# A change to a kernel

A Trainium2 kernel in raw Bass. Each change is traced through the code before it is run; then its result is given, and at the end why.

## The inputs

From the reference program:

~~~python
kernel_name = 'mk_gnn_resnorm_d4_gnn_r32_8fe7c4'
~~~

The reference program's inputs, by name, type and shape:

~~~text
x: float32 [64, 768]
src: int32 [2112]
dst: int32 [2112]
edge_type_3: int32 [2112]
edge_type_8: int32 [2112]
L0_gnn_query_embs: float32 [8, 64, 768]
L0_gnn_W_rel1: float32 [3, 768, 768]
L0_gnn_W_root1: float32 [768, 768]
L0_gnn_b1: float32 [768]
L0_gnn_W_rel2: float32 [3, 768, 768]
L0_gnn_W_root2: float32 [768, 768]
L0_gnn_b2: float32 [768]
L0_gnn_Wg: float32 [768, 1536]
L0_gnn_bg: float32 [768]
L0_gnn_Wq: float32 [768, 1536]
L0_gnn_bq: float32 [768]
L1_gnn_W1: float32 [768, 768]
L1_gnn_b1: float32 [768]
L1_gnn_W2: float32 [768, 768]
L1_gnn_b2: float32 [768]
L2_gnn_W1: float32 [768, 768]
L2_gnn_att_src1: float32 [768]
L2_gnn_att_dst1: float32 [768]
L2_gnn_b1: float32 [768]
L2_gnn_W2: float32 [768, 768]
L2_gnn_att_src2: float32 [768]
L2_gnn_att_dst2: float32 [768]
L2_gnn_b2: float32 [768]
L3_gnn_W1: float32 [8, 768, 768]
L3_gnn_root1: float32 [768, 768]
L3_gnn_b1: float32 [768]
L3_gnn_W2: float32 [8, 768, 768]
L3_gnn_root2: float32 [768, 768]
L3_gnn_b2: float32 [768]
~~~

## The kernel

This version passes the check below. Parts that the changes do not touch are left out, as marked.

~~~python
from contextlib import ExitStack
import concourse.bass as bass
import numpy as np
from concourse import mybir
F32 = mybir.dt.float32
BF16 = mybir.dt.bfloat16
I32 = mybir.dt.int32
ALU = mybir.AluOpType
ACT = mybir.ActivationFunctionType
AX = mybir.AxisListType
P = 128
N = 64
D = 768
HD = D // 2
KC = D // P
E = 2112
FULL = E // P
REST = E - FULL * P
ET = FULL + 1
B, L = 8, 64
NB = N // B
TILES = N // 2
EPS = 1e-5
SLOPE = 0.2
R3, R8 = 3, 8
MAT = KC * D
FAR = 3e38
NAMES = (["rel1_0", "rel1_1", "rel1_2", "root1", "rel2_0", "rel2_1", "rel2_2", "root2",
          "Wg_h", "Wg_q", "Wq_h", "Wq_q", "gcn1", "gcn2", "gat1", "gat2"]
         + [f"r8a_{r}" for r in range(R8)] + ["r8a_root"] + [f"r8b_{r}" for r in range(R8)] + ["r8b_root"])
LOADS = (["Q", "Wg_q", "rel1_0", "rel1_1", "rel1_2", "root1", "Wg_h", "Wq_h", "Wq_q",
          "rel2_0", "rel2_1", "rel2_2", "root2", "Wg_h", "Wq_h", "Wq_q", "gcn1", "gcn2", "gat1", "gat2"]
         + [f"r8a_{r}" for r in range(R8)] + ["r8a_root"] + [f"r8b_{r}" for r in range(R8)] + ["r8b_root"])
GB = 3
WGQ_PARTS = 3
FIRST_SLOTS = 5
GATE_SLOTS = 3
ALL_SLOTS = FIRST_SLOTS + GATE_SLOTS + 1
WIDE_FROM = LOADS.index("gat2")
BIAS = ["L0_b1", "L0_b2", "L0_bq", "L1_b1", "L1_b2", "L2_b1", "L2_b2", "L3_b1", "L3_b2", "L0_bg"]
C_EYE = 0
C_SUM = C_EYE + N
C_AVG = C_SUM + 2 * N - 2
C_DIF = C_AVG + P
C_PAIR = C_DIF + P
C_MEAN = C_PAIR + P
C_ONE = C_MEAN + P
C_ID = C_ONE + P
C_END = C_ID + P
Q_TILES = TILES // B
S_EYE = 0
S_SEL = S_EYE + P
S_GATHER = S_SEL + Q_TILES * P
G_WIDTH = P + 2 * NB
S_END = S_GATHER + 4 * G_WIDTH
BF16_ONE = 0x3F80
def constants():
# ... lines 58 to 64 left out
    c[:, C_DIF:C_DIF + P] = np.eye(P, dtype=np.float32) - same / 2
    c[:, C_PAIR:C_PAIR + P] = same
    c[:, C_MEAN:C_MEAN + P] = same / D
    c[:, C_ONE:C_ONE + P] = 1
    c[:, C_ID:C_ID + P] = np.eye(P, dtype=np.float32)
    return c
def bf16_constants():
    s = np.zeros((P, S_END), np.uint16)
    one = np.uint16(BF16_ONE)
    p = np.arange(P)
    s[:, S_EYE:S_EYE + P][p[:, None] % N == p[None, :] % N] = one
    for k in range(Q_TILES):
        for i in range(2):
            col = S_SEL + k * P + i * N
            s[np.arange(N), col + np.arange(N)] = one
            for part in range(3):
                s[N + NB * part + 2 * k + i, col:col + N] = one
    for g in range(2):
        for h in range(2):
            col = S_GATHER + (2 * g + h) * G_WIDTH + 2 * NB
            for j in range(4):
                for n in range(NB):
                    s[h * N + (4 * g + j) * NB + n, col + 32 * j + n] = one
    return s
def bias_picks():
    c = np.zeros((len(BIAS), len(BIAS) * N), np.float32)
    for i in range(len(BIAS)):
        c[i, i * N:(i + 1) * N] = 1
    return c
def ring():
    slots, held, uses, out = [], {}, {}, []
    for i in range(len(LOADS)):
        if i < WIDE_FROM:
            s = i % FIRST_SLOTS
        elif i < WIDE_FROM + ALL_SLOTS - FIRST_SLOTS:
            s = FIRST_SLOTS + i - WIDE_FROM
        else:
            s = slots[i - ALL_SLOTS]
        slots.append(s)
        uses[s] = uses.get(s, 0) + (i >= 2)
        out.append((s, uses[s], held.get(s)))
        held[s] = i
    return out
RING = ring()
KEEP_START = 14
KEEP_ALPHA, KEEP_NORM, KEEP_NORM_BIAS, KEEP_PARTS, KEEP_EXP, KEEP_RELU = 8, 4, 1, 4, 13, 2
CHUNKS = [h * KC // 2 + k for k in range(KC // 2) for h in range(2)]
VAR_AT = 3
LATE = 2
FIRST, LAST = slice(0, P), slice(P, HD)
TURNS = ["rgcn1", "g1_h", "g1_q", "rgcn2", "g2_h", "g2_q", "gcn1", "gcn2", "gat1", "gat2", "r8a", "r8a_x", "r8b"]
CONVS = ["rgcn1", "rgcn2", "gcn1", "gcn2", "gat1", "gat2", "r8a", "r8b"]
def build(nc, x, edges, edges_rest, consts, consts16, picks, biases, query_t, query, att, weights, out):
    with ExitStack() as ctx:
        def sb(name, shape, dt=F32):
            return ctx.enter_context(nc.sbuf_tensor(name, shape, dt))
        def sem(name):
            return ctx.enter_context(nc.semaphore(name))
        def sems(what, names):
            return {n: sem(f"{what}_{n}") for n in names}
        ps_t = ctx.enter_context(nc.psum_tensor("ps_t", [P, 2, 512], F32))
        ps_xa = ctx.enter_context(nc.psum_tensor("ps_xa", [P, 2, 512], F32))
        ps_x, ps_acc = ps_xa[:, 0, :], ps_xa[:, 1, :]
        ps_g = ctx.enter_context(nc.psum_tensor("ps_g", [P, 4, 512], F32))
        ps_qi = ps_t[:, :, 0:HD // 2]
        ps_s = ps_t[:, 1, :]
        acc, acc2 = ps_acc[:, 0:HD], ps_t[:, 0, 0:HD]
        acc_alpha = ps_x[:, 0:HD]
        keep = ps_g[:, 3, 0:HD]
        def early_ps(turn):
            return (ps_acc if turn.endswith("_q") else ps_x)[:, 0:LATE * N]
        def late_ps(turn):
            return (ps_t[:, 1, :] if turn in ("rgcn1", "r8a_x") else ps_g[:, 3, :])[:, 0:(KC - LATE) * N]
        w_ring = sb("w_ring", [P, FIRST_SLOTS, MAT])
        gatebuf = sb("gatebuf", [P, GATE_SLOTS, MAT])
        flat = gatebuf[:, :, :].rearrange("p a b -> p (a b)")
        by_batch = flat.rearrange("p (g s i f) -> p g s i f", g=GATE_SLOTS, s=2, i=GB)
        by_batch16 = flat.bitcast(BF16).rearrange("p (g s i f) -> p g s i f", g=GATE_SLOTS, s=2, i=GB)
        def q_rows(b):
            return by_batch[:, b // GB, 0, b % GB, :]
        def qg_hm(b):
            return by_batch16[:, b // GB, 1, b % GB, 0:D]
        def lows(b):
            return by_batch16[:, b // GB, 1, b % GB, D:2 * D]
        work = sb("work", [P, 4 * HD + MAT])
        y_s = work[:, 0:4 * HD].rearrange("p (s h f) -> p s h f", s=2, h=2)
        att_s = work[:, 4 * D:6 * D].rearrange("p (t f) -> p t f", t=2)
        prod = work[:, 6 * D:8 * D].rearrange("p (t f) -> p t f", t=2)
        hot8 = work[:, 0:ET * R8 * N // 2].bitcast(BF16).rearrange("p (t k) -> p t k", t=ET)
        hot3 = flat[:, 0:ET * R3 * N // 2].bitcast(BF16).rearrange("p (t k) -> p t k", t=ET)
        att_rows = sb("att_rows", [P, 4, HD])
        hot_src = att_rows[:, :, :].rearrange("p a b -> p (a b)")[:, 0:ET * P // 2].bitcast(BF16).rearrange("p (t k) -> p t k", t=ET)
        cst = sb("cst", [P, C_END])
        cst16 = sb("cst16", [P, S_END], mybir.dt.uint16)
        bias_sel = sb("bias_sel", [len(BIAS), len(BIAS) * N])
        bias_rows = sb("bias_rows", [len(BIAS), D])
        iota = flat[:, MAT:MAT + R8 * N]
        iota_i = flat[:, MAT + R8 * N:MAT + 2 * R8 * N].bitcast(I32)
        edges_i = sb("edges_i", [P, 4, FULL], I32)
        rest_i = sb("rest_i", [REST, 4], I32)
        edges_f = sb("edges_f", [P, 4, ET])
        keys = sb("keys", [P, 2, ET])
        a3 = sb("a3", [P, 3, N])
        a8 = sb("a8", [P, R8 * N])
        cnt8 = work[:, ET * R8 * N // 2:ET * R8 * N // 2 + R8 * N]
        c_sd = sb("c_sd", [P, 2, N])
        c_ds = sb("c_ds", [P, N])
        far = sb("far", [P, N])
        mask = sb("mask", [P, N])
        dinv_row = sb("dinv_row", [P, N])
        dinv_col = sb("dinv_col", [P, 1])
        deg = sb("deg", [P, 1])
        xs = {n: sb(f"x_{n}", [P, HD]) for n in ("in", "a", "b", "y")}
        cnt3, raw3 = xs["b"][:, 0:R3 * N], xs["b"][:, R3 * N:2 * R3 * N]
        x_low = sb("x_low", [P, HD])
        parts = by_batch16[:, GATE_SLOTS - 1, 0, GB - 1, :]
        high = parts[:, 0:2 * HD].rearrange("p (t f) -> p t f", t=2)
        mid, low = parts[:, 2 * HD:3 * HD], parts[:, 3 * HD:4 * HD]
        th = x_low
        qi = sb("qi", [P, HD])
        alpha = xs["b"]
        warm = x_low[:, :].bitcast(BF16)
        xt = sb("xt", [P, KC * N])
# ... lines 188 to 199 left out
        def bias_pick(i):
            return bias_sel[:, i * N:(i + 1) * N]
        bits = cst16[:, :].bitcast(BF16)
        eye_b = bits[:, S_EYE:S_EYE + P]
        def sel(k):
            return bits[0:N + 32, S_SEL + k * P:S_SEL + (k + 1) * P]
        def gather(g, h, part):
            at = S_GATHER + (2 * g + h) * G_WIDTH + 2 * NB - NB * part
            return bits[:, at:at + P]
        def last_of(name):
            return {"hg_g1": 7, "al_g1": 9, "hg_g2": 14, "al_g2": 16, "gcn1": 17, "gcn2": 18, "gat1": 19, "gat2": 20}[name]
        first_load = {"rgcn1": 2, "rgcn2": 9, "r8a": 20, "r8b": 20 + R8 + 1}
        def slot(i):
            s = RING[i][0]
            if s == ALL_SLOTS - 1:
                return work[:, 4 * HD:]
            return w_ring[:, s, :] if s < FIRST_SLOTS else gatebuf[:, s - FIRST_SLOTS, :]
        def gathered_rows(b):
            return (lows(b)[N:N + 32, :].rearrange("p (h f) -> p h f", h=2),
                    (ps_t if b < 4 else ps_g[:, 2:4, :])[32 * (b % 4):32 * (b % 4) + 32, :, 0:HD])
        def qi_quarter(h, group, part):
            q = 2 * h + part
            r = h * N + 32 * group
            return qi[r:r + 32, part * HD // 2:(part + 1) * HD // 2], ps_qi[32 * q:32 * q + 32, group, :]
        const_in, edges_in, x_in, bias_in, att_in = (sem(n) for n in ("const_in", "edges_in", "x_in", "bias_in", "att_in"))
        query_in = [sem(f"query_in_{g}") for g in range(GATE_SLOTS)]
# ... lines 226 to 238 left out
        const16_in = sem("const16_in")
        state = sems("state", CONVS[1:])
        xt_done, xt_early, xt_late = sem("xt_done"), sem("xt_early"), sem("xt_late")
        relational = ["rgcn1", "rgcn2", "r8a", "r8b"]
        y_done, y_v, y_a, y_used, summed = (sems(n, relational) for n in ("y_done", "y_v", "y_a", "y_used", "summed"))
        gates = ["g1", "g2"]
        h_ready, hg_high, hg_split = (sems(n, gates) for n in ("h_ready", "hg_high", "hg_split"))
        gathered, rows_v, rows_a = (sems(n, gates) for n in ("gathered", "rows_v", "rows_a"))
        qi_v, qi_a = sems("qi_v", gates), sems("qi_a", gates)
        tile_sum, tile_sig, tile_prod, tile_red = (sems(n, gates) for n in ("tile_sum", "tile_sig", "tile_prod", "tile_red"))
        tanh_done, al_done = (sems(n, gates) for n in ("tanh_done", "al_done"))
        sum_ready, mean_ps, square_ready, square_ps, var_ready, rstd_ready = (
            sem(n) for n in ("sum_ready", "mean_ps", "square_ready", "square_ps", "var_ready", "rstd_ready"))
# ... lines 252 to 262 left out
        def _(sp):
            sp.dma_start(edges_i[:, :, :], edges).then_inc(edges_in, 16)
            sp.dma_start(rest_i[:, :], edges_rest).then_inc(edges_in, 16)
            def load(i):
                s, _, before = RING[i]
                if before is not None:
                    sp.wait_ge(used, before + 1)
                sp.dma_start(slot(i), weights[NAMES.index(LOADS[i])]).then_inc(loaded[s], 16)
# ... lines 271 to 283 left out
            for h in range(2):
                sp.dma_start(xs["in"][h * N:(h + 1) * N, :], x[:, h * HD:(h + 1) * HD]).then_inc(x_in, 16)
            for i in range(2, FIRST_SLOTS):
                load(i)
            sp.wait_ge(counts3, 1)
            sp.wait_ge(hot8_ready, 2)
            for g, first in enumerate(range(0, B, GB)):
                n = min(GB, B - first)
                sp.dma_start(by_batch[0:N, g, 0, 0:n, :], query[:, first:first + n, :]).then_inc(query_in[g], 16)
# ... lines 293 to 302 left out
            for h in range(2):
                sp.dma_start(out[:, h * HD:(h + 1) * HD], xs["y"][h * N:(h + 1) * N, :]).then_inc(out_done, 16)
            sp.wait_ge(out_done, 32)
        @block.gpsimd
# ... lines 307 to 324 left out
        def _(pe):
            mm = nc.tensor.matmul
            def weights_of(i):
                pe.wait_ge(loaded[RING[i][0]], 16 * RING[i][1])
                return slot(i).rearrange("p (c n) -> p c n", c=KC)
            def bias(name, to):
                i = BIAS.index(name)
                for h in range(2):
                    mm(to[h * N:(h + 1) * N, :], bias_pick(i), bias_rows[:, h * HD:(h + 1) * HD],
                       start=True, stop=False)
            def keep_clock(n):
                for _ in range(n):
                    mm(keep, eye_b, bits[:, 0:HD], start=True, stop=True)
            def step_w(i, lhs, start, stop, to, chunks=range(KC), turn=None):
                w = weights_of(i)
                for k in chunks:
                    if turn and k in (0, LATE):
                        pe.wait_ge(xt_late if k else xt_early, TURNS.index(turn) + 1)
                    for h in range(2):
                        ins = mm(to[h * N:(h + 1) * N, :], lhs[:, k * N:(k + 1) * N], w[:, CHUNKS[k], h * HD:(h + 1) * HD],
                                 start=start and k == 0, stop=stop and k == KC - 1)
                if k == KC - 1:
                    ins.then_inc(used, 1)
            def transposed(src, rhs, turn, *ready):
                for k in range(KC // 2):
                    if k < 2:
                        for s, before in ready:
                            pe.wait_ge(s, before + k + 1)
                    dst = early_ps(turn)[:, k * P:(k + 1) * P] if 2 * k < LATE else late_ps(turn)[:, (2 * k - LATE) * N:(2 * k + 2 - LATE) * N]
                    if rhs is None:
                        ins = nc.tensor.transpose(dst, src[:, k * P:(k + 1) * P], identity)
                    else:
                        ins = mm(dst, src[:, k * P:(k + 1) * P], rhs, start=True, stop=True)
                    if 2 * k + 2 in (LATE, KC):
                        ins.then_inc(xt_done, 1)
# ... lines 360 to 391 left out
            mm(ps_x[:, 0:N], c_sd[0:N, :, :].rearrange("p a n -> p (a n)"), eye[0:N, :], start=True, stop=True)
            mm(ps_x[:, N:2 * N], one[0:N, :], c_sd[0:N, 0, :], start=True, stop=True).then_inc(cds_ps, 1)
            for k in range(3):
                query_block(1, k)
# ... lines 396 to 404 left out
            pe.wait_ge(a8_copied, 1)
            mm(ps_acc[:, :], one[0:N, :], a8[0:N, :], start=True, stop=True).then_inc(cnt8_ps, 1)
            pe.wait_ge(bias_in, 32)
            bias("L0_b1", acc2)
            def gcn1(load):
                transposed(xs["y"], None, "gcn1", (state["gcn1"], 0))
                step_w(load, xt, True, False, acc, range(VAR_AT), "gcn1")
                variance(0)
                step_w(load, xt, False, True, acc, range(VAR_AT, KC), "gcn1")
                pe.wait_ge(gcn_copied, 1)
                for h in range(2):
                    ins = mm(acc2[h * N:(h + 1) * N, :], al_t[:, h, :], y_s[:, 0, 0, :], start=False, stop=True)
                ins.then_inc(gcn_summed, 1)
            def gcn2(load):
                transposed(xs["a"], al_t[:, :, :].rearrange("p h n -> p (h n)"), "gcn2", (state["gcn2"], 0))
                step_w(load, xt, False, True, acc, turn="gcn2")
            def conv(name, load, src, adj, odd, rels, to):
# ... lines 422 to 425 left out
                def times_w(p):
# ... lines 427 to 430 left out
                    for h in range(2):
                        for k in range(KC):
                            if p == 0 and h == 0 and k in (0, LATE):
                                pe.wait_ge(xt_late if k else xt_early, TURNS.index(name) + 1)
                            for r in range(2):
                                ins = mm(ps_g[r * N:(r + 1) * N, 2 * (p % 2) + h, 0:HD], xt[:, k * N:(k + 1) * N],
                                         ws[r][:, CHUNKS[k], h * HD:(h + 1) * HD], start=k == 0, stop=k == KC - 1)
                        ins.then_inc(*((used, 2) if h else (y_done[name], 1)))
                        if name == "r8a" and p == 0 and h == 0:
                            variance(2)
                def times_a(p):
                    pe.wait_ge(y_v[name], p + 1)
                    if p < pairs:
                        pe.wait_ge(y_a[name], p + 1)
                    for h in range(2):
                        rhs = y_s[:, p % 2, h, :] if p < pairs else y_s[:, p % 2, 0, :]
                        ins = mm(to[h * N:(h + 1) * N, :], adj(p) if p < pairs else odd(h), rhs,
                                 start=False, stop=p == steps - 1)
                    ins.then_inc(summed[name] if p == steps - 1 else y_used[name], 1)
                for p in range(pairs):
                    times_w(p)
                    if name == "r8a" and p == 1:
                        pe.wait_ge(x_ready, 3)
                        transposed(xs["in"], None, "r8a_x")
                    if p:
                        times_a(p - 1)
# ... lines 457 to 459 left out
                if name == "r8a":
                    step_w(load + rels, qit, False, False, to, turn="r8a_x")
                else:
                    step_w(load + rels, xt, False, False, to)
                times_a(steps - 1)
            def gate(g, load):
                if g == "g1":
                    pe.wait_ge(a8_ready, 2)
                bias("L0_bg", acc)
                transposed(xs["a"], None, f"{g}_h", (h_ready[g], 0))
                step_w(load, xt, False, True, acc, turn=f"{g}_h")
                def alpha_of_h(chunks):
                    step_w(load + 1, xt, False, False, acc_alpha, chunks)
                bias("L0_bq", acc_alpha)
                alpha_of_h(range(0, 2))
                pe.wait_ge(const16_in, 16)
                for i in range(2):
                    for h in range(2):
                        for part, src in enumerate((high[:, 0, :], mid, low)):
                            if i == 0 and h == 0:
                                pe.wait_ge(*((hg_high[g], 1), (hg_split[g], 1), (hg_split[g], 2))[part])
                            ins = mm((ps_t[:, h, 0:HD] if i == 0 else ps_g[:, 2 + h, 0:HD]), gather(i, h, part), src,
                                     start=part == 0, stop=part == 2)
                    ins.then_inc(gathered[g], 1)
                pe.wait_ge(qg_split, B)
                pe.wait_ge(qg_placed, 4 * B)
                def add(t):
                    b = t // Q_TILES
                    if t % Q_TILES == 0:
                        pe.wait_ge(rows_a[g] if b % 2 else rows_v[g], b // 2 + 1)
                    if t >= 2:
                        pe.wait_ge(tile_sig[g], t - 1)
                    if t == 1:
                        alpha_of_h(range(2, 4))
                        pe.wait_ge(rows_v[g], B // 2)
                        pe.wait_ge(rows_a[g], B // 2)
                    for h in range(2):
                        dst = ps_g[:, 2 * (t % 2) + h, 0:HD]
                        mm(dst, eye_b, qg_hm(b)[:, h * HD:(h + 1) * HD], start=True, stop=False)
                        ins = mm(dst, sel(t % Q_TILES), lows(b)[0:N + 32, h * HD:(h + 1) * HD], start=False, stop=True)
                    ins.then_inc(tile_sum[g], 1)
                def reduce(t):
                    pe.wait_ge(tile_prod[g], t + 1)
                    if t == 0:
                        pe.wait_ge(rows_v[g], 2)
                        pe.wait_ge(rows_a[g], 2)
                    half = TILES // 2
                    w0 = C_SUM + N - 2 - 2 * (t % half)
                    for q in range(4):
                        ins = mm(ps_qi[32 * q:32 * q + 32, t // half, :], cst[:, w0:w0 + 32],
                                 prod[:, t % 2, q * HD // 2:(q + 1) * HD // 2],
                                 start=t % half == 0, stop=t % half == half - 1)
                    ins.then_inc(tile_red[g], 1)
                for t in range(TILES + 2):
                    if t < TILES:
                        add(t)
                    if t >= 2:
                        reduce(t - 2)
                    if t == TILES:
                        alpha_of_h(range(4, KC))
                pe.wait_ge(qi_v[g], 2)
                pe.wait_ge(qi_a[g], 2)
                bias("L0_b2" if g == "g1" else "L1_b1", acc2)
                transposed(qi, None, f"{g}_q", (qi_v[g], 2), (qi_a[g], 2))
                step_w(load + 2, qit, False, True, acc_alpha, turn=f"{g}_q")
            def mean(n):
                pe.wait_ge(sum_ready, n + 1)
                mm(ps_s[:, 0:1], cst[:, C_MEAN:C_MEAN + P], st[:, 0:1], start=True, stop=True).then_inc(mean_ps, 1)
            def variance(n):
                pe.wait_ge(square_ready, n + 1)
                mm(ps_s[:, 1:2], cst[:, C_MEAN:C_MEAN + P], st[:, 1:2], start=True, stop=True).then_inc(square_ps, 1)
            def last_norm():
                pe.wait_ge(mv_ready, 1)
                mm(ps_s[:, 0:2], cst[:, C_AVG:C_AVG + P], mv[:, :], start=True, stop=True)
                mm(ps_s[:, 2:3], cst[:, C_DIF:C_DIF + P], mv[:, 0:1], start=True, stop=True).then_inc(mv_ps, 1)
            def attend(name):
                pe.wait_ge(diag_ready[name], 1)
                mm(ps_s[:, 0:N], one, diag[:, :], start=True, stop=True)
                pe.wait_ge(terms[name], 3 if name == "gat1" else 2)
                mm(ps_s[:, N:N + 1], cst[:, C_PAIR:C_PAIR + P], st[:, 6:7] if name == "gat1" else a_part[:, 1:2], start=True, stop=True).then_inc(logits_ps[name], 1)
                keep_clock(KEEP_EXP)
                pe.wait_ge(alpha_ready[name], 1)
                mm(ps_x[:, 0:N], e_t[0:N, 3:5, :].rearrange("p a n -> p (a n)"), eye[0:N, :],
                   start=True, stop=True).then_inc(alphat_ps[name], 1)
                pe.wait_ge(alphat_ready[name], 2)
# ... lines 545 to 548 left out
                if name == "gat1":
                    keep_clock(KEEP_RELU)
            def pair3(p):
                return a3[:, 0, :]
            def odd3(h):
                return a3[:, 1 + h, :]
            def pair8(p):
                return a8[:, 2 * p * N:(2 * p + 1) * N]
            load = 2
            pe.wait_ge(a3_zeros, 2)
            pe.wait_ge(qg_read, B)
            conv("rgcn1", load, xs["in"], pair3, odd3, R3, acc2)
            gate("g1", load + 4)
            load += 7
            keep_clock(KEEP_ALPHA)
            conv("rgcn2", load, xs["b"], pair3, odd3, R3, acc2)
            gate("g2", load + 4)
            load += 7
            keep_clock(KEEP_ALPHA + KEEP_NORM)
            mean(0)
            keep_clock(KEEP_NORM)
            gcn1(load)
            bias("L1_b2", acc)
            gcn2(load + 1)
            keep_clock(KEEP_NORM)
            mean(1)
            keep_clock(KEEP_NORM)
            for k, name in enumerate(gats):
                src = xs["y"] if k == 0 else xs["a"]
                transposed(src, None, name, (state[name], 0))
                step_w(load + 2 + k, xt, True, False, acc2, range(VAR_AT), name)
                if k == 0:
                    variance(1)
                step_w(load + 2 + k, xt, False, True, acc2, range(VAR_AT, KC), name)
                bias(f"L2_b{k + 1}", acc)
                keep_clock(KEEP_PARTS)
                attend(name)
            bias("L3_b1", acc2)
            keep_clock(KEEP_NORM_BIAS)
            mean(2)
            bias("L3_b2", acc)
            load += 4
            conv("r8a", load, xs["y"], pair8, None, R8, acc2)
            mm(acc, identity, xs["in"][:, :], start=False, stop=False)
            conv("r8b", load + 1 + R8, xs["a"], pair8, None, R8, acc)
            last_norm()
        @block.scalar
        def _(act):
            copy = nc.scalar.copy
            def t_copy(turn, to=xt):
                act.wait_ge(xt_done, 2 * TURNS.index(turn) + 2)
                copy(to[:, LATE * N:], late_ps(turn)).then_inc(xt_late, 1)
            act.wait_ge(power_set, 1)
            nc.scalar.activation(table[:, :], power[:, 0:1], ACT.Sigmoid)
            for m in range(B):
                if m == B - 1:
                    t_copy("rgcn1")
                if m < B - 1:
                    act.wait_ge(qg_ps, m + 1)
                else:
                    act.wait_ge(used, 2)
                if m >= 2:
                    act.wait_ge(qg_split, m - 1)
                copy(high[:, m % 2, :], ps_g[:, m % 4, 0:HD]).then_inc(qg_high, 1)
                h, k = m // (B // 2), m % (B // 2)
                cols = slice(h * HD, (h + 1) * HD)
                act.wait_ge(qg_high, m + 1)
                for hh in range(2):
                    r = slice(hh * N, (hh + 1) * N)
                    copy(qg_hm(2 * k + hh)[r, cols], high[r, m % 2, :]).then_inc(qg_placed, 1)
                act.wait_ge(qg_mid, m + 1)
                for hh in range(2):
                    r, other = slice(hh * N, (hh + 1) * N), slice((1 - hh) * N, (2 - hh) * N)
                    copy(qg_hm(2 * k + hh)[other, cols], mid[r, :]).then_inc(qg_placed, 1)
            def y_copy(name, rels):
                for p in range(rels // 2):
                    act.wait_ge(used, first_load[name] + 2 * p + 2)
                    if p >= 2:
                        act.wait_ge(y_used[name], p - 1)
                    dst, src = y_s[:, p % 2, 1, :], ps_g[:, 2 * (p % 2) + 1, 0:HD]
                    if name == "r8a":
                        act.wait_ge(rstd_ready, 3)
                        nc.scalar.activation(dst, src, ACT.Copy, scale=st[:, 4:5]).then_inc(y_a[name], 1)
                    else:
                        copy(dst, src).then_inc(y_a[name], 1)
                    if name == "r8a" and p == 1:
                        t_copy("r8a_x", qit)
            def double_query(g):
                act.wait_ge(query_in[g], 16)
                n = min(GB, B - g * GB)
                copy(by_batch[N:P, g, 0, 0:n, :], by_batch[0:N, g, 0, 0:n, :]).then_inc(query_doubled, 1)
            def gate(g):
                def gate_sums(group):
                    act.wait_ge(tile_red[g], (group + 1) * TILES // 2)
                    for part in range(2):
                        copy(*qi_quarter(1, group, part)).then_inc(qi_a[g], 1)
                t_copy(f"{g}_h")
                act.wait_ge(used, last_of(f"hg_{g}"))
                copy(high[:, 0, :], acc).then_inc(hg_high[g], 1)
                for b in range(1, B, 2):
                    act.wait_ge(gathered[g], b // 4 + 1)
                    copy(*gathered_rows(b)).then_inc(rows_a[g], 1)
                for t in range(TILES):
                    if t == TILES // 2 + 3:
                        gate_sums(0)
                    act.wait_ge(tile_sum[g], t + 1)
                    if t >= 2:
                        act.wait_ge(tile_prod[g], t - 1)
                    nc.scalar.activation(att_s[:, t % 2, :].rearrange("p (h f) -> p h f", h=2),
                                         ps_g[:, 2 * (t % 2):2 * (t % 2) + 2, 0:HD], ACT.Sigmoid).then_inc(tile_sig[g], 1)
                gate_sums(1)
                act.wait_ge(qi_v[g], 4)
                act.wait_ge(qi_a[g], 4)
                nc.scalar.activation(th[:, :], qi[:, :], ACT.Tanh).then_inc(tanh_done[g], 1)
                t_copy(f"{g}_q", qit)
                act.wait_ge(used, last_of(f"al_{g}"))
                nc.scalar.activation(alpha[:, :], acc_alpha, ACT.Sigmoid).then_inc(al_done[g], 1)
            double_query(0)
            double_query(1)
            y_copy("rgcn1", R3)
            double_query(2)
            gate("g1")
            t_copy("rgcn2")
            y_copy("rgcn2", R3)
            gate("g2")
            t_copy("gcn1")
            t_copy("gcn2")
            for name in gats:
                t_copy(name)
                act.wait_ge(exp_in[name], 1)
                nc.scalar.activation(e_t[:, 1, :], e_t[:, 0, :], ACT.Exp, bias=st[:, 7:8], scale=-1.0).then_inc(exp_done[name], 1)
                act.wait_ge(alphat_ps[name], 1)
                copy(al_t[N:P, 1, :], ps_x[N:P, 0:N]).then_inc(alphat_ready[name], 1)
            t_copy("r8a")
            y_copy("r8a", R8)
            t_copy("r8b")
            y_copy("r8b", R8)
        @block.vector
        def _(dve):
            v = nc.vector
            made = [0]
            def link(ins):
                made[0] += 1
                ins.then_inc(vec, 1)
                dve.wait_ge(vec, made[0])
            def tell(ins, s, value=1):
                ins.then_inc(s, 1)
                dve.wait_ge(s, value)
            f_src, f_dst, f_t3, f_t8 = (edges_f[:, k, :] for k in range(4))
            v.memset(warm, 0.0).then_inc(warm_set, 1)
            v.memset(edges_f[REST:P, :, FULL], -1.0)
            dve.wait_ge(edges_in, 32)
            v.tensor_copy(edges_f[0:REST, :, FULL], rest_i[:, :])
            link(v.tensor_copy(edges_f[:, :, 0:FULL], edges_i[:, :, :]))
            dve.wait_ge(iota_made, 1)
            link(v.tensor_copy(iota, iota_i))
            link(v.scalar_tensor_tensor(out=keys[:, 0, :], in0=f_t3, scalar=float(N), in1=f_dst, op0=ALU.mult, op1=ALU.add))
            link(v.scalar_tensor_tensor(out=keys[:, 1, :], in0=f_t8, scalar=float(N), in1=f_dst, op0=ALU.mult, op1=ALU.add))
            v.tensor_tensor(hot_src[:, :, :].rearrange("p t (a n) -> p t a n", a=2),
                            f_src.unsqueeze(2).unsqueeze(3).to_broadcast([P, ET, 2, N]),
                            iota[:, 0:N].unsqueeze(1).unsqueeze(1).to_broadcast([P, ET, 2, N]),
                            ALU.is_equal).then_inc(hot3_ready, 1)
# ... lines 711 to 713 left out
            def split_block(m):
                h, k = m // (B // 2), m % (B // 2)
                cols = slice(h * HD, (h + 1) * HD)
                dve.wait_ge(qg_high, m + 1)
                hi = high[:, m % 2, :]
# ... lines 719 to 721 left out
                tell(v.tensor_copy(mid[:, :], x_low[:, :]), qg_mid, m + 1)
                link(v.tensor_tensor(low[:, :], x_low[:, :], mid[:, :], ALU.subtract))
                for hh in range(2):
                    ins = v.tensor_copy(lows(2 * k + hh)[0:N, cols], low[hh * N:(hh + 1) * N, :])
                tell(ins, qg_split, m + 1)
            def one_hot8(half):
                n = (ET + 1 - half) // 2
                t = slice(ET - n, ET) if half else slice(0, n)
                v.tensor_tensor(hot8[:, t, :], keys[:, 1, t].unsqueeze(2).to_broadcast([P, n, R8 * N]),
                                iota.unsqueeze(1).to_broadcast([P, n, R8 * N]), ALU.is_equal).then_inc(hot8_ready, 1)
            def t_copy(turn, to=xt):
                dve.wait_ge(xt_done, 2 * TURNS.index(turn) + 1)
                v.tensor_copy(to[:, 0:LATE * N], early_ps(turn)).then_inc(xt_early, 1)
            split_block(0)
            one_hot8(0)
            dve.wait_ge(const_in, 16)
            dve.wait_ge(counts3, 1)
            tell(v.tensor_copy(raw3, ps_t[:, 0, 0:R3 * N]), a3_copied)
            link(v.tensor_tensor(mask[:, :], raw3[:, 0:N], raw3[:, N:2 * N], ALU.add))
            link(v.tensor_tensor(far[:, :], raw3[:, 2 * N:3 * N], eye, ALU.add))
            tell(v.tensor_tensor(c_sd[:, :, :], mask[:, :].unsqueeze(1).to_broadcast([P, 2, N]),
                                 far[:, :].unsqueeze(1).to_broadcast([P, 2, N]), ALU.add), csd_ready)
            split_block(1)
            dve.wait_ge(cnt3_ps, 1)
            link(v.tensor_scalar(cnt3[:, :], ps_t[:, 1, 0:R3 * N], 1.0, None, ALU.max))
            link(v.reciprocal(cnt3[:, :], cnt3[:, :]))
            for rows, r, to in ((0, 0, 0), (1, 1, 0), (0, 2, 1), (1, 2, 2)):
                half, cols = slice(rows * N, (rows + 1) * N), slice(r * N, (r + 1) * N)
                v.tensor_tensor(a3[half, to, :], raw3[half, cols], cnt3[half, cols], ALU.mult).then_inc(a3_ready, 1)
            dve.wait_ge(cds_ps, 1)
            link(v.tensor_copy(c_ds[:, :], ps_x[:, 0:N]))
            link(v.tensor_reduce(deg[:, :], c_ds[:, :], AX.X, ALU.add))
            v.tensor_copy(dinv_row[:, :], ps_x[:, N:2 * N]).then_inc(deg_ready, 1)
            split_block(2)
            one_hot8(1)
# ... lines 757 to 762 left out
            def rest_of_adjacency():
                dve.wait_ge(cnt8_ps, 1)
                link(v.tensor_scalar(cnt8[:, :], ps_acc[:, :], 1.0, None, ALU.max))
                link(v.reciprocal(cnt8[:, :], cnt8[:, :]))
                by_pair = [m[half * N:(half + 1) * N, :].rearrange("p (q r n) -> p q r n", q=R8 // 2, r=2)
                           for half in range(2) for m in (a8, cnt8)]
                for half in range(2):
                    m, scale = by_pair[2 * half:2 * half + 2]
                    v.tensor_tensor(m[:, :, 0, :], m[:, :, half, :], scale[:, :, half, :], ALU.mult).then_inc(a8_ready, 1)
                dve.wait_ge(dinv_ready, 2)
                dve.wait_ge(zeros_set, 1)
                for h in range(2):
                    r = slice(h * N, (h + 1) * N)
                    link(v.scalar_tensor_tensor(out=al_t[r, h, :], in0=c_sd[r, 0, :], scalar=dinv_col[r, :], in1=dinv_row[r, :],
                                                op0=ALU.mult, op1=ALU.mult))
                link(v.tensor_scalar(mask[:, :], c_ds[:, :], 0.0, None, ALU.is_gt))
                link(v.tensor_scalar(far[:, :], mask[:, :], 1.0, -FAR, ALU.subtract, ALU.mult))
            def y_copy(name, rels):
                for p in range((rels + 1) // 2):
                    if p < rels // 2:
                        dve.wait_ge(y_done[name], p + 1)
                    else:
                        dve.wait_ge(used, first_load[name] + rels)
                    if p >= 2:
                        dve.wait_ge(y_used[name], p - 1)
                    dst, src = y_s[:, p % 2, 0, :], ps_g[:, 2 * (p % 2), 0:HD]
                    if name == "r8a":
                        v.tensor_scalar(dst, src, st[:, 4:5], None, ALU.mult).then_inc(y_v[name], 1)
                    else:
                        v.tensor_copy(dst, src).then_inc(y_v[name], 1)
                    if name == "r8a" and p == 1:
                        t_copy("r8a_x", qit)
            def relu(name, done, src):
                if name in gats:
                    dve.wait_ge(mix_done[name], 1)
                elif name in relational:
                    dve.wait_ge(summed[name], 1)
                elif name == "gcn1":
                    dve.wait_ge(gcn_summed, 1)
                else:
                    dve.wait_ge(used, last_of(name))
                for cols in (FIRST, LAST):
                    v.tensor_scalar(xs["a"][:, cols], src[:, cols], 0.0, None, ALU.max).then_inc(done, 1)
            def gate(g):
                h = xs["a"]
                t_copy(f"{g}_h")
                dve.wait_ge(used, last_of(f"hg_{g}"))
                dve.wait_ge(hg_high[g], 1)
                link(v.tensor_tensor(x_low[:, :], acc, high[:, 0, :], ALU.subtract))
                tell(v.tensor_copy(mid[:, :], x_low[:, :]), hg_split[g], 1)
                v.tensor_tensor(low[:, :], x_low[:, :], mid[:, :], ALU.subtract).then_inc(hg_split[g], 1)
                for b in range(0, B, 2):
                    dve.wait_ge(gathered[g], b // 4 + 1)
                    v.tensor_copy(*gathered_rows(b)).then_inc(rows_v[g], 1)
                dve.wait_ge(query_doubled, GATE_SLOTS)
                def gate_sums(group):
                    dve.wait_ge(tile_red[g], (group + 1) * TILES // 2)
                    for part in range(2):
                        v.tensor_copy(*qi_quarter(0, group, part)).then_inc(qi_v[g], 1)
                for t in range(TILES):
                    b = t // Q_TILES
                    if t == TILES // 2 + 3:
                        gate_sums(0)
                    dve.wait_ge(tile_sig[g], t + 1)
                    if t >= 2:
                        dve.wait_ge(tile_red[g], t - 1)
                    v.tensor_tensor(prod[:, t % 2, :], att_s[:, t % 2, :], q_rows(b), ALU.mult).then_inc(tile_prod[g], 1)
                gate_sums(1)
                t_copy(f"{g}_q", qit)
                dve.wait_ge(tanh_done[g], 1)
                link(v.tensor_tensor(th[:, :], th[:, :], h[:, :], ALU.subtract))
                if g == "g2":
                    link(v.tensor_tensor(xs["a"][:, :], xs["a"][:, :], xs["in"][:, :], ALU.add))
                dve.wait_ge(al_done[g], 1)
                link(v.tensor_tensor(alpha[:, :], alpha[:, :], th[:, :], ALU.mult))
            def center(n, other, res, done):
                y = xs["y"]
                tell(v.tensor_tensor_reduce(y[:, :], other, res, 1.0, 0.0, ALU.add, ALU.add, st[:, 0:1]), sum_ready, n + 1)
                dve.wait_ge(mean_ps, n + 1)
                for cols in (FIRST, LAST):
                    v.tensor_scalar(y[:, cols], y[:, cols], ps_s[:, 0:1], None, ALU.subtract).then_inc(done, 1)
            def scale(n, centered):
                y = xs["y"]
                dve.wait_ge(centered, 2)
                v.tensor_tensor_reduce(x_low[:, :], y[:, :], y[:, :], 1.0, 0.0, ALU.mult, ALU.add, st[:, 1:2]).then_inc(square_ready, 1)
                dve.wait_ge(square_ps, n + 1)
                v.tensor_scalar(st[:, 3:4], ps_s[:, 1:2], EPS, None, ALU.add).then_inc(var_ready, 1)
                dve.wait_ge(rstd_ready, n + 1)
                tell(v.tensor_scalar(xs["in"][:, :], y[:, :], st[:, 4:5], None, ALU.mult), x_ready, n + 1)
            def last_norm():
                link(v.bn_stats(stat[:, :], acc))
                v.bn_aggr(mv[:, :], stat[:, :]).then_inc(mv_ready, 1)
                dve.wait_ge(mv_ps, 1)
                link(v.tensor_scalar(st[:, 5:6], ps_s[:, 1:2], EPS, None, ALU.add))
                v.scalar_tensor_tensor(out=st[:, 3:4], in0=ps_s[:, 2:3], scalar=ps_s[:, 2:3], in1=st[:, 5:6],
                                       op0=ALU.mult, op1=ALU.add).then_inc(var_ready, 1)
                dve.wait_ge(rstd_ready, 4)
                v.tensor_scalar(xs["y"][:, :], acc, ps_s[:, 0:1], st[:, 4:5], ALU.subtract, ALU.mult).then_inc(result, 1)
            rest_of_adjacency()
            y_copy("rgcn1", R3)
            relu("rgcn1", h_ready["g1"], acc2)
            gate("g1")
            for cols in (FIRST, LAST):
                v.tensor_tensor(xs["b"][:, cols], alpha[:, cols], xs["a"][:, cols], ALU.add).then_inc(state["rgcn2"], 1)
            t_copy("rgcn2")
            y_copy("rgcn2", R3)
            relu("rgcn2", h_ready["g2"], acc2)
            gate("g2")
            center(0, alpha[:, :], xs["a"][:, :], state["gcn1"])
            t_copy("gcn1")
            scale(0, state["gcn1"])
            dve.wait_ge(used, last_of("gcn1"))
            v.tensor_scalar(y_s[:, 0, 0, :], acc, st[:, 4:5], None, ALU.mult).then_inc(gcn_copied, 1)
            relu("gcn1", state["gcn2"], acc2)
            t_copy("gcn2")
            dve.wait_ge(used, last_of("gcn2"))
            center(1, acc, xs["in"][:, :], state["gat1"])
            dve.wait_ge(att_in, 16 * 8)
            for k, name in enumerate(gats):
                t_copy(name)
                if k == 0:
                    scale(1, state["gat1"])
                dve.wait_ge(used, last_of(name))
                for a in range(2):
                    v.tensor_tensor_reduce(x_low[:, :], acc2, att_rows[:, 2 * k + a, :], 1.0, 0.0,
                                           ALU.mult, ALU.add, a_part[:, a:a + 1]).then_inc(terms[name], 1)
                    dve.wait_ge(terms[name], a + 1)
                    if k == 0 and a == 0:
                        v.tensor_scalar(diag[:, :], eye, a_part[:, 0:1], st[:, 4:5], ALU.mult, ALU.mult).then_inc(diag_ready[name], 1)
                    elif a == 0:
                        v.tensor_scalar(diag[:, :], eye, a_part[:, 0:1], None, ALU.mult).then_inc(diag_ready[name], 1)
                    elif k == 0:
                        v.tensor_scalar(st[:, 6:7], a_part[:, 1:2], st[:, 4:5], None, ALU.mult).then_inc(terms[name], 1)
                if k == 0:
                    v.tensor_scalar(qi[:, :], acc2, st[:, 4:5], None, ALU.mult).then_inc(h_copied[name], 1)
                else:
                    v.tensor_copy(qi[:, :], acc2).then_inc(h_copied[name], 1)
                dve.wait_ge(logits_ps[name], 1)
                link(v.tensor_scalar(e_t[:, 0, :], ps_s[:, 0:N], ps_s[:, N:N + 1], -1.0, ALU.add, ALU.mult))
                link(v.scalar_tensor_tensor(out=e_t[:, 2, :], in0=e_t[:, 0, :], scalar=SLOPE, in1=e_t[:, 0, :],
                                            op0=ALU.mult, op1=ALU.min))
                v.tensor_tensor_reduce(e_t[:, 0, :], e_t[:, 2, :], far[:, :], 1.0, FAR,
                                       ALU.add, ALU.min, st[:, 7:8]).then_inc(exp_in[name], 1)
                dve.wait_ge(exp_done[name], 1)
                link(v.tensor_tensor_reduce(e_t[:, 2, :], e_t[:, 1, :], c_ds[:, :], 1.0, 0.0, ALU.mult, ALU.add, st[:, 5:6]))
                link(v.reciprocal(st[:, 6:7], st[:, 5:6]))
                v.tensor_scalar(e_t[:, 3:5, :], e_t[:, 2, :].unsqueeze(1).to_broadcast([P, 2, N]), st[:, 6:7], None, ALU.mult).then_inc(alpha_ready[name], 1)
                dve.wait_ge(alphat_ps[name], 1)
                v.tensor_copy(al_t[0:N, 0, :], ps_x[0:N, 0:N]).then_inc(alphat_ready[name], 1)
                if k == 0:
                    relu(name, state["gat2"], acc)
            dve.wait_ge(mix_done["gat2"], 1)
            center(2, acc, xs["in"][:, :], state["r8a"])
            t_copy("r8a")
            scale(2, state["r8a"])
            y_copy("r8a", R8)
            relu("r8a", state["r8b"], acc2)
            t_copy("r8b")
            y_copy("r8b", R8)
            dve.wait_ge(summed["r8b"], 1)
            last_norm()
def kernel(**inputs):
# ... lines 925 to 927 left out
    def chunked(w):
        return w.reshape(KC, P, -1).transpose(1, 0, 2).reshape(P, -1)
    mats = {"root1": get["L0_gnn_W_root1"], "root2": get["L0_gnn_W_root2"],
            "Wg_h": get["L0_gnn_Wg"][:, :D].T, "Wg_q": get["L0_gnn_Wg"][:, D:].T,
# ... lines 932 to 957 left out
    args = [nc.dram_tensor(f"in_{k}", a.shape, mybir.dt.from_np(a.dtype), kind="ExternalInput").ap() for k, a in arrays.items()]
    out = nc.dram_tensor("out", (N, D), F32, kind="ExternalOutput").ap()
    build(nc, *args, out)
    r = run_bass_kernel_spmd(nc, [{f"in_{k}": a for k, a in arrays.items()}], core_ids=[0])
    return r.results[0]["out"]
~~~

## The check

Each version is built for the chip and then run in the instruction-level simulator with its race detector on. The run must end, and the outputs must be finite and agree with the reference within bounds. A version can fail by a data race, a semaphore race, a deadlock, NaN or inf, wrong values, a read of memory that it has not written, or a refusal by the build. The simulator fills memory that was never written with NaN and refuses most reads of bytes that still belong to an earlier tile. The race detector takes semaphore waits and drains, with what follows from them, as order. Queue order serves between TensorE's matmuls and transposes, except in the row-tile case below; on another engine it does not order a compute instruction's write after an earlier compute instruction's read, whatever the distance. It also counts as data races, when nothing orders them, two engines on one PSUM bank and 32-partition quadrant, reads included; two matmuls from different row tiles of one tiling mode into one bank and quadrant; and two Pool instructions in which different Q7 cores both read or both write the same 16 partitions, the cores being counted from each operand's start partition. A wait on an engine's compute instruction covers its earlier compute instructions. Most reads of SBUF or PSUM bytes last written under another tensor's name are refused, padding included.

## Change 1, to the kernel above

~~~diff
--- before.py
+++ after.py
@@ -107,7 +107,7 @@
     return out
 RING = ring()
 KEEP_START = 14
-KEEP_ALPHA, KEEP_NORM, KEEP_NORM_BIAS, KEEP_PARTS, KEEP_EXP, KEEP_RELU = 8, 4, 1, 4, 13, 2
+KEEP_ALPHA, KEEP_NORM, KEEP_NORM_BIAS, KEEP_PARTS, KEEP_EXP, KEEP_RELU = 6, 4, 1, 4, 13, 2
 CHUNKS = [h * KC // 2 + k for k in range(KC // 2) for h in range(2)]
 VAR_AT = 3
 LATE = 2
@@ -132,7 +132,7 @@
         acc_alpha = ps_x[:, 0:HD]
         keep = ps_g[:, 3, 0:HD]
         def early_ps(turn):
-            return (ps_acc if turn.endswith("_q") else ps_x)[:, 0:LATE * N]
+            return (ps_acc if turn in ("g1_q", "rgcn2", "g2_q") else ps_x)[:, 0:LATE * N]
         def late_ps(turn):
             return (ps_t[:, 1, :] if turn in ("rgcn1", "r8a_x") else ps_g[:, 3, :])[:, 0:(KC - LATE) * N]
         w_ring = sb("w_ring", [P, FIRST_SLOTS, MAT])
@@ -662,7 +662,8 @@
                 nc.scalar.activation(th[:, :], qi[:, :], ACT.Tanh).then_inc(tanh_done[g], 1)
                 t_copy(f"{g}_q", qit)
                 act.wait_ge(used, last_of(f"al_{g}"))
-                nc.scalar.activation(alpha[:, :], acc_alpha, ACT.Sigmoid).then_inc(al_done[g], 1)
+                for cols in (FIRST, LAST):
+                    nc.scalar.activation(alpha[:, cols], acc_alpha[:, cols], ACT.Sigmoid).then_inc(al_done[g], 1)
             double_query(0)
             double_query(1)
             y_copy("rgcn1", R3)
@@ -833,8 +834,11 @@
                 link(v.tensor_tensor(th[:, :], th[:, :], h[:, :], ALU.subtract))
                 if g == "g2":
                     link(v.tensor_tensor(xs["a"][:, :], xs["a"][:, :], xs["in"][:, :], ALU.add))
-                dve.wait_ge(al_done[g], 1)
-                link(v.tensor_tensor(alpha[:, :], alpha[:, :], th[:, :], ALU.mult))
+                for i, cols in enumerate((FIRST, LAST)):
+                    dve.wait_ge(al_done[g], i + 1)
+                    link(v.tensor_tensor(alpha[:, cols], alpha[:, cols], th[:, cols], ALU.mult))
+                    if g == "g1":
+                        v.tensor_tensor(xs["b"][:, cols], alpha[:, cols], xs["a"][:, cols], ALU.add).then_inc(state["rgcn2"], 1)
             def center(n, other, res, done):
                 y = xs["y"]
                 tell(v.tensor_tensor_reduce(y[:, :], other, res, 1.0, 0.0, ALU.add, ALU.add, st[:, 0:1]), sum_ready, n + 1)
@@ -862,8 +866,6 @@
             y_copy("rgcn1", R3)
             relu("rgcn1", h_ready["g1"], acc2)
             gate("g1")
-            for cols in (FIRST, LAST):
-                v.tensor_tensor(xs["b"][:, cols], alpha[:, cols], xs["a"][:, cols], ALU.add).then_inc(state["rgcn2"], 1)
             t_copy("rgcn2")
             y_copy("rgcn2", R3)
             relu("rgcn2", h_ready["g2"], acc2)
~~~

### Trace

1. The diff, hunk by hunk.
   - `KEEP_ALPHA` goes from 8 to 6. It sets the number of dummy matmuls into `keep = ps_g[:, 3, 0:HD]`.
   - `early_ps` picks `ps_acc` for `g1_q`, `rgcn2` and `g2_q`. Before, it did so for names ending in `_q`.
   - The ScalarE sigmoid in `gate` is split into FIRST (columns 0:128) and LAST (128:384). It reads `acc_alpha` in `ps_x`, writes `alpha = xs["b"]`, and increments `al_done[g]` twice.
   - The VectorE `gate` waits `al_done` 1, then 2, multiplies by halves, and for g1 adds `xs["a"]` into `xs["b"]` with increments of `state["rgcn2"]`.
   - The old loop of two adds after `gate("g1")` is removed.

2. `early_ps` by name. `TURNS` has two names ending in `_q`, `g1_q` and `g2_q`, and both stay in the tuple. The only turn that moves is `rgcn2`. With `LATE = 2`, `2 * k < LATE` holds for k=0 only, so one [128,128] transpose moves from `ps_x[:, 0:128]` to `ps_acc[:, 0:128]`. `ps_xa` is [P, 2, 512] fp32, 2 KiB per half, so the two lie in separate banks. Writer and reader both call `early_ps(turn)`: `transposed` on TensorE and `t_copy` on VectorE. They agree.

3. Who last used `ps_acc` before this transpose? In gate g1 it held the Wg_h product, read by `copy(high[:, 0, :], acc)` on ScalarE and by the `x_low` subtract on VectorE. TensorE then waits `hg_high` and `hg_split` before the gather matmuls, so both reads are over. Next `transposed(qi, None, "g1_q", ...)` writes `ps_acc[:, 0:128]`, and VectorE's `t_copy("g1_q", qit)` reads it, incrementing `xt_early` to 3. `step_w(load + 2, qit, ..., turn="g1_q")` waits `xt_early >= TURNS.index("g1_q") + 1 = 3` before its first matmul. TensorE therefore knows that read is complete before it reaches rgcn2.

4. Who uses `ps_acc` after it? VectorE's `t_copy("rgcn2")` waits `xt_done >= 2*3+1 = 7`, which the k=0 transpose supplies. `times_w` at p=0, h=0, k=0 waits `xt_early >= 4`. The next TensorE write there is `bias("L0_bg", acc)` in gate g2, later in TensorE's own stream, so the VectorE read precedes it. During conv rgcn2 the sums go to `acc2` in `ps_t` and the products to `ps_g`, so no open group sits in `ps_acc`. By the Trainium skill's PSUM page a `first_mm` write clears bits for the whole bank and the quadrants written, but the gate group there is finished and the next begins with `start=True`. No partial sum is lost.

5. Could the earlier start collide with the second sigmoid? After `used >= 9`, ScalarE runs FIRST, then LAST, both reading `ps_x`. VectorE, after `al_done >= 1`, multiplies and adds FIRST and increments `state["rgcn2"]` to 1. TensorE may then run the k=0 transpose while ScalarE still reads `ps_x`. Had the transpose stayed in `ps_x`, the two engines would meet in one bank; it now writes the other bank. The remaining transposes go to `ps_g[:, 3, 0:256]`, also another bank. Not a conflict.

6. When is `ps_x` next written? In `transposed(xs["a"], None, "g2_h", (h_ready["g2"], 0))`. `h_ready["g2"]` comes from VectorE's `relu` for rgcn2, far behind its wait `al_done["g1"] >= 2`, so both sigmoid reads are finished. For g2, the next `ps_x` write is the gcn1 early transpose, waiting `state["gcn1"]`, from `center(0, ...)` after `al_done["g2"] >= 2`. The order holds there too.

7. SBUF overlap in `xs["b"]`. The k=0 transpose reads columns 0:128; ScalarE LAST and VectorE LAST write 128:384. These are disjoint bytes. k=1 waits `before + k + 1 = 2`, the LAST add, and k=2 reads 256:384, also inside LAST. The call of `transposed` inside `conv` is in lines 422 to 425, left out. The semaphore still receives two increments in the same order, FIRST final and then LAST final, so whatever waits on it sees the same guarantee about these columns of `xs["b"]`.

8. VectorE neighbours. For i=0: wait `al_done` 1, `link(mul)` waits on `vec`, then the add reads `alpha[:, 0:128]` and writes the same bytes in place. For i=1: wait `al_done` 2, linked multiply on 128:384, add. The multiply-to-add read has the link. `th` was linked at its subtract. `made[0]` rises once per link, so the extra link per gate keeps the waits exact. The adds do not touch `vec`.

9. Does `al_done` become ambiguous? Its two increments come from ScalarE, which the Trainium skill's PSUM page calls strict FIFO; value 1 can only be FIRST and value 2 LAST. The printed waiters are VectorE's alone, and there is one semaphore per gate.

10. Writes after the add's reads. The adds read `xs["a"]`; its next writer is `relu("rgcn2")`, which waits `summed["rgcn2"]`. That increment follows TensorE work that consumed both `state["rgcn2"]` increments, so both adds are covered. `th` (`x_low`) is next written in gate g2, after the linked multiplies. In g2 ScalarE writes `alpha` over bytes TensorE transposed; it waits `used >= 16`, which follows those transposes on TensorE.

11. The removed loop carried no wait of its own. Its adds used the same columns and the same two increments. Between the new place and the old one, g1 has nothing else in `gate`, so `t_copy("rgcn2")` still follows them. For g2 there are two linked halves and no add; `center(0, alpha[:, :], ...)` reads all 384 columns after both links.

12. `xt` reuse. VectorE's and ScalarE's copies for rgcn2 overwrite `xt`, last read by `alpha_of_h(range(4, KC))`. Both wait on `xt_done` increments by later TensorE instructions, and TensorE completes matmuls in order. The earlier start moves no read past them.

13. `KEEP_ALPHA = 6`: six dummy matmuls into `ps_g[:, 3]` before the transposes. That bank was read by ScalarE's `t_copy("g1_q")`, and `step_w` waited `xt_late` before finishing. The count orders nothing. Before `mean(0)`, 10 replace 12, also only timing.

14. Operand legality. The ScalarE slices read fp32 PSUM at byte offsets 0 and 512 and write fp32 SBUF; the VectorE operands are all SBUF starting at partition 0. Values are elementwise the same as before.

15. Weighing. The riskiest access is the k=0 rgcn2 transpose running beside the LAST sigmoid. Its new bank closes the collision, while `xt_early >= 3` before it and `xt_early >= 4` after it close reuse of `ps_acc`. No fault was found in the printed lines. The residue is the unprinted start of `conv`. The forecast is a pass.

Verdict before the run: it passes the check (chance of passing: 94 in 100).

### Result

The version passed the check.

## Why change 1 passed

A near version failed with a data race:

~~~text
PsumBankConflict: PSUM bank conflict (core 0): PE WRITE(ps_xa) and the earlier Activation READ(ps_xa) both use PSUM bank 2, partitions 0-31, and nothing orders them: the earlier instruction is Activation instruction #92 and engine PE is only synchronized with Activation instructions through #91.
Prior Instruction I-1963 : ACT Activation out=[dt.float32@x_b_set+128:[[384, 128], [1, 256]]] in=[dt.float32@ps_xa_set+128:[[1024, 128], [1, 256]], 0, 1, 0] func=ActivationFunctionType.Sigmoid  update:S[al_done_g1]++1
[cut]
~~~

From that version to this one:

~~~diff
--- before.py
+++ after.py
@@ -133,5 +133,5 @@
         keep = ps_g[:, 3, 0:HD]
         def early_ps(turn):
-            return (ps_acc if turn.endswith("_q") else ps_x)[:, 0:LATE * N]
+            return (ps_acc if turn in ("g1_q", "rgcn2", "g2_q") else ps_x)[:, 0:LATE * N]
         def late_ps(turn):
             return (ps_t[:, 1, :] if turn in ("rgcn1", "r8a_x") else ps_g[:, 3, :])[:, 0:(KC - LATE) * N]
~~~

The place most likely to break is the start of conv `rgcn2`. The sigmoid now runs in two halves, and VectorE adds FIRST into `xs["b"]` and raises `state["rgcn2"]` after `al_done` reaches 1. TensorE may then begin the k=0 transpose while ScalarE still reads `acc_alpha[:, cols]` for LAST, which lies in `ps_x`.

The line that keeps this right is `return (ps_acc if turn in ("g1_q", "rgcn2", "g2_q") else ps_x)[:, 0:LATE * N]`: the transpose writes the other bank of `ps_xa`.

The near version differs only there, so its `rgcn2` transpose went to `ps_x`. Its message names a PE write of `ps_xa` against the Sigmoid reading `ps_xa_set+128` with 256 columns, the LAST half, in PSUM bank 2; PE was synchronized only through Activation #91, one instruction before #92. The message cuts off the PE instruction, but the one line that differs moves only the `rgcn2` transpose, so that transpose is the PE write.

The rule, in the message and on the PSUM skill page, is that two engines may not use one bank and quadrant unordered, even at disjoint columns: the transpose takes columns 0:128, the read 128:384. In `ps_acc` the earlier `g1_q` copy is closed by the `xt_early` wait of 3.

On a chip. No chip run of this version is shown, and a pass in the simulator leaves that open.

The trace in hindsight. Step 5 decided it: it saw that the second sigmoid may still read `ps_x` and that the transpose "now writes the other bank"; the near version's run confirms the collision otherwise. Step 3 closed the reuse of `ps_acc`; the recounted turn indices 2 and 3 give waits of 3 and 4, and `xt_done` 7.



Step 7 rested on lines 422 to 425, left out, for the waits of conv's `transposed` call; the pass settles that doubt for the checker.

To carry over. When a split producer lets TensorE start before another engine's last PSUM read is done, check that each TensorE write that nothing orders after that read goes to a different bank or quadrant; disjoint columns of one bank and quadrant do not help.
